# A change to a kernel

A Trainium2 kernel in raw Bass. Each change is traced through the code before it is run; then its result is given, and at the end why.

## The inputs

From the reference program:

~~~python
kernel_name = 'mk_flamingo_gated_d4_seqx_r8_97fbf6'
~~~

The reference program's inputs, by name, type and shape:

~~~text
x: float32 [2, 512, 128]
ctx_1024: float32 [2, 77, 128]
mask_1x1xSxS2_bk1: bool [1, 1, 512, 77]
mask_BxSx1_ik1: int32 [2, 512, 1]
g_xattn: float32 [4]
g_ffn: float32 [4]
L0_xattn_Wq: float32 [128, 128]
L0_xattn_Wk: float32 [128, 128]
L0_xattn_Wv: float32 [128, 128]
L0_xattn_Wp: float32 [128, 128]
L0_xattn_bp: float32 [128]
L0_xattn_lq1: float32 [4]
L0_xattn_lk1: float32 [4]
L0_xattn_lq2: float32 [4]
L0_xattn_lk2: float32 [4]
L0_xattn_subln_w: float32 [8]
L0_ffn_router_w: float32 [128, 8]
L0_ffn_w1: float32 [8, 128, 512]
L0_ffn_w2: float32 [8, 512, 128]
L1_xattn_Wq: float32 [128, 128]
L1_xattn_bq: float32 [128]
L1_xattn_Wk: float32 [128, 128]
L1_xattn_bk: float32 [128]
L1_xattn_Wv: float32 [128, 128]
L1_xattn_bv: float32 [128]
L1_xattn_Wo: float32 [128, 128]
L1_xattn_bo: float32 [128]
L1_ffn_W_r: float32 [128, 128]
L1_ffn_W_k: float32 [128, 128]
L1_ffn_W_v: float32 [128, 128]
L1_ffn_mu_r: float32 [128]
L1_ffn_mu_k: float32 [128]
L2_xattn_Wq: float32 [128, 128]
L2_xattn_bq: float32 [128]
L2_xattn_Wk: float32 [128, 128]
L2_xattn_bk: float32 [128]
L2_xattn_Wv: float32 [128, 128]
L2_xattn_bv: float32 [128]
L2_xattn_Wo: float32 [128, 128]
L2_xattn_bo: float32 [128]
L2_ffn_router_w: float32 [8, 128]
L2_ffn_router_bias: float32 [8]
L2_ffn_sw1: float32 [128, 256]
L2_ffn_sw3: float32 [128, 256]
L2_ffn_sw2: float32 [256, 128]
L2_ffn_ew1: float32 [8, 128, 128]
L2_ffn_ew2: float32 [8, 128, 128]
L3_xattn_Wq: float32 [128, 128]
L3_xattn_bq: float32 [128]
L3_xattn_Wk: float32 [128, 128]
L3_xattn_bk: float32 [128]
L3_xattn_Wv: float32 [128, 128]
L3_xattn_bv: float32 [128]
L3_xattn_Wo: float32 [128, 128]
L3_xattn_bo: float32 [128]
L3_ffn_mosa_router_w: float32 [128, 8]
L3_ffn_mosa_wqkv: float32 [128, 8, 192]
L3_ffn_mosa_wo: float32 [512, 128]
L3_ffn_dense_wqkv: float32 [128, 8, 192]
L3_ffn_dense_wo: float32 [512, 128]
~~~

## The kernel

This version passes the check below. Parts that the changes do not touch are left out, as marked.

~~~python
from contextlib import ExitStack
import numpy as np
import concourse.bass as bass
from concourse import mybir
F32 = mybir.dt.float32
I32 = mybir.dt.int32
U8 = mybir.dt.uint8
ALU = mybir.AluOpType
ACT = mybir.ActivationFunctionType
AX = mybir.AxisListType
D = 128
B = 2
T = 512
N = B * T
NT = N // 128
TB = T // 128
SK = 77
E = 8
CAP = N // E
F = 512
# ... lines 21 to 24 left out
ATTN = [dict(layer=0, nsub=4, nh=8, scale=0.5),
# ... lines 26 to 30 left out
KBANK = [4, 7, 6]
VBANK = [(6, 6), (2, 4), (2, 3)]
NG = 3
# ... lines 34 to 46 left out
NHD = 8
HP = 64
ROT = 32
SEL = T // 8
def made(b, s):
    return SPARSE.index((b, s)) + 1
PAIRS = B * NHD // 2
# ... lines 54 to 57 left out
TURNS = [(3,), (2,), (0, 1)]
NS = len(TURNS) * PAIRS
def tiles_done(n):
    r, i = divmod(n, len(TURNS))
    return TB * r + (1, 2, 4)[i]
RING = [("pair", 0), ("turn", 0), ("pair", 1)]
for _n in range(1, NS):
    RING.append(("turn", _n))
    if _n % 3 == 2 and _n // 3 + 2 < PAIRS:
        RING.append(("pair", _n // 3 + 2))
# ... lines 68 to 97 stand in the diff
DVE_CHUNKS = [None, (0,)]
ROW_BANKS, MAX_BANK, SUM_BANK, KEY_BANKS = (0, 1), 2, 3, (4, 5, 6, 7)
NU3 = 4
FIRST = dict(query=8, q_placed=8, scores=16, max=16, max_turned=8, added=8, turned_scores=48, exps=48, weighed=8,
             o_placed=8, turned_sums=8, taken=8, turned=2, att_done=2, projected=2, y_placed=2)
def signals(c):
    return dict(wide=1, keys=1, k_placed=1, values=B, v_placed=B)
# ... lines 105 to 115 left out
def columns(*widths):
    at, out = 0, {}
# ... lines 118 to 128 left out
COLS = columns(("g", 8), ("lq1", 4), ("lk1", 4), ("lq2", 4), ("lk2", 4), ("subln", 1), ("bp", 1),
# ... lines 130 to 157 left out
    one = np.repeat((r0[:, None, :, None] // SK == np.arange(3)), NG, 1)
# ... lines 159 to 182 left out
def build(nc, A, out):
    with ExitStack() as ctx:
        sems = {}
        def S(name):
            if name not in sems:
                sems[name] = ctx.enter_context(nc.semaphore(name))
            return sems[name]
        def sb(name, shape, dt=F32):
            return ctx.enter_context(nc.sbuf_tensor(name, shape, dt))
        PS = ctx.enter_context(nc.psum_tensor("PS", [128, 8, 512], F32))
# ... lines 193 to 204 left out
        wmoe = sb("wmoe", [128, 2 * E * F])
        w1 = wmoe[:, 0:E * F].rearrange("p (e f) -> p e f", e=E)
        w2 = wmoe[:, E * F:2 * E * F].rearrange("p (e c d) -> p e c d", e=E, c=4)
        sw13 = sb("sw13", [128, 2, 256])
        sw2 = sb("sw2", [128, 2, 128])
# ... lines 210 to 216 stand in the diff
        maskq = sb("maskq", [128, TB, SK], U8)
        mask3f = sb("mask3", [128, N])
        mask3 = mask3f[:].bitcast(I32)
# ... lines 220 to 222 left out
        def C3(name, p0=0, p=128):
            lo, hi = CONST3[name]
            return cst3[p0:p, lo:hi]
# ... lines 226 to 231 left out
        ident = C("ident")
# ... lines 233 to 236 left out
        tg = sb("tg", [128, 8])
# ... lines 238 to 245 left out
        WIDE = [None] + [keys[:, 1024 + 512 * n:1536 + 512 * n].rearrange("p (n f) -> p n f", n=2) for n in range(2)]
# ... lines 247 to 262 left out
        OT = sb("OT", [128, B, 2, T])
# ... lines 264 to 291 left out
        rt = sb("rt", [128, 10, 64])
        PX = [wmoe[:, 4 * T * n:4 * T * (n + 1)].rearrange("p (g t) -> p g t", g=4) for n in range(2)]
        mxn3 = wmoe[:, 13 * T:14 * T].rearrange("p (t r) -> p t r", t=TB)
# ... lines 295 to 301 stand in the diff
        AVT = wmoe[:, 8 * T:16 * T].rearrange("p (b n t) -> p b n t", b=B, n=4)
        GT = [sq[:, 0, :], sq[:, 1, :], xc[:, 0, :], xc[:, 1, :]]
        xg = att[:, 0, :]
        sqk = OT[0:64, 0]
        spv = OT[0:64, 1]
        spp = att[0:64, 1, :]
        spo = yb[0:64, 0, :]
        sdiff = yb[0:64, 1, :]
        sps = sb("sps", [64, 4, 8])
        trig = wa[0:32].rearrange("p n a d -> p n (a d)")
        places = wa[64:65].rearrange("p n a d -> p (n a d)")[:, 0:512]
        slot = sb("slot", [128, 4])
        spz = rt[:, 0:8, :].rearrange("p (q a) c -> p q (a c)", q=4)
# ... lines 315 to 321 stand in the diff
        block = ctx.enter_context(nc.Block())
        loads = [[("xT", x[:]), ("const", cst[:])],
                 [("wa0", wa0), ("ctx", ctxr[:]), ("cols", cols[:])],
                 [("rw0", rw0[:]), ("w1", wmoe[:, 0:E * F]), ("w2", wmoe[:, E * F:2 * E * F])],
# ... lines 326 to 334 left out
        def _(sp):
            for n, group in enumerate(loads):
# ... lines 337 to 346 left out
                for name, dst in group:
                    shape, src = dst.shape, A[name]
                    if len(shape) == 3:
                        src = src.rearrange("p (a b) -> p a b", a=shape[1])
                    elif len(shape) == 4:
                        src = src.rearrange("p (a b c) -> p a b c", a=shape[1], b=shape[2])
                    sp.dma_start(dst, src).then_inc(S(f"loaded_{n}"), 16)
# ... lines 354 to 376 left out
        xb = [x[:, b * T:(b + 1) * T] for b in range(B)]
        @block.tensor
        def _(pe):
            def mm(o, l, r, start=True, stop=True):
                return nc.tensor.matmul(o, l, r, start=start, stop=stop, skip_group_check=True)
            def keep_clock(bank, *widths):
                for w in widths:
                    mm(PS[:, bank, 0:w], ident, cst[:, 0:w])
# ... lines 385 to 417 left out
            def attention0():
# ... lines 419 to 421 left out
                def scores(u, half):
                    pe.wait_ge(S("st_q_placed"), u + 1)
                    if u or half:
                        pe.wait_ge(S("st_max"), 2 * u + half)
                    b, s = divmod(u, 4)
                    for t in (2 * half, 2 * half + 1):
                        for g in range(NG):
                            rows = slice(32 * g, 32 * g + 32)
                            last = mm(PS[:, g, t % 2 * 256:t % 2 * 256 + GK], QA0[rows, u, t * 128:(t + 1) * 128],
                                      KA0[rows, b, s, :])
                    last.then_inc(S("st_scores"), 1)
# ... lines 433 to 444 left out
                def weigh(u, c):
                    b, s = divmod(u, 4)
                    for g in range(NG):
                        m = chunk0(g, c)[1]
                        pe.wait_ge(S("st_exps"), 6 * u + 3 * c + g + 1)
                        last = mm(PS[32 * g:32 * g + 32, 6, :], VA0[0:m, b, s % 2, g, c, :], P0[3 * c + g][0:m, :],
                                  start=(c == 0), stop=(c == 1))
                    if c == 1:
                        last.then_inc(S("st_weighed"), 1)
# ... lines 454 to 459 left out
                def turn(b):
                    pe.wait_ge(S("l0_rms_done"), b + 1)
                    for t in range(TB):
                        last = nc.tensor.transpose(PS[:, 7, t * 128:(t + 1) * 128], ot0[:, b, t, 0:128], ident)
                    last.then_inc(S("st_turned"), 1)
# ... lines 465 to 547 left out
            def scores2(u, tiles):
# ... lines 549 to 555 left out
                width = c["rows"] // 4
# ... lines 557 to 562 left out
            def attention(a, i, w):
# ... lines 564 to 569 left out
                def turn_keys(u, *js):
# ... lines 571 to 578 left out
                    turned = lambda j, t: nc.tensor.transpose(
# ... lines 580 to 588 left out
                def weigh(u, j):
# ... lines 590 to 595 left out
                    width = 64 + nh
# ... lines 597 to 601 left out
                def turn(b):
                    pe.wait_ge(s_("o_taken"), nsub * (b + 1))
                    if b == 1:
                        pe.wait_ge(s_("y_placed"), 1)
                    for t in range(TB):
                        last = nc.tensor.transpose(PS[:, 7, t * 128:(t + 1) * 128], OT[:, b, 0, t * 128:(t + 1) * 128],
                                                   ident)
                    last.then_inc(s_("turned"), 1)
# ... lines 610 to 643 left out
            def attention3():
# ... lines 645 to 649 left out
                def scores(u, half):
                    b, s = divmod(u, 2)
                    pe.wait_ge(S("st_q_placed"), FIRST["q_placed"] + u + 1)
                    if u or half:
                        pe.wait_ge(S("st_max"), FIRST["max"] + 2 * u + half)
                    for t in (2 * half, 2 * half + 1):
                        for z in range(2):
                            rows = slice(64 * z, 64 * z + 64)
                            last = mm(PS[:, ROW_BANKS[z], t % 2 * 154:t % 2 * 154 + 154], QA[rows, u, t * 128:(t + 1) * 128],
                                      KD3[rows, b, s, :])
                    last.then_inc(S("st_scores"), 1)
# ... lines 661 to 676 left out
                def weigh(u):
                    b, s = divmod(u, 2)
                    pe.wait_ge(S("st_exps"), FIRST["exps"] + 2 * u + 2)
                    if u:
                        pe.wait_ge(S("st_taken"), FIRST["taken"] + u)
                    for g in range(4):
                        last = mm(PS[32 * g:32 * g + 32, SUM_BANK, :], va3[:, b, 4 * s + g, :], PX[u % 2][0:SK, g, :])
                    last.then_inc(S("st_weighed"), 1)
# ... lines 685 to 689 left out
                def turn(b):
                    pe.wait_ge(S("st_taken"), FIRST["taken"] + 2 * (b + 1))
                    if b == 0:
                        pe.wait_ge(S("st_added"), FIRST["added"] + NU3)
                    else:
                        pe.wait_ge(S("st_y_placed"), FIRST["y_placed"] + 1)
                    for t in range(TB):
                        last = nc.tensor.transpose(PS[:, MAX_BANK, t * 128:(t + 1) * 128], OT[:, b, 0, t * 128:(t + 1) * 128],
                                                   ident)
                    last.then_inc(S("st_turned"), 1)
                def project(b):
                    pe.wait_ge(S("st_att_done"), FIRST["att_done"] + b + 1)
# ... lines 702 to 715 left out
                for u in range(NU3):
# ... lines 717 to 725 left out
                    if u == 3:
                        turn(0)
                        keep_clock(ROW_BANKS[0], 512)
                        project(0)
                    weigh(u)
                ln_centre(7, 0)
                turn_sums(NU3 - 1)
                ln_variance(7, 0)
# ... lines 734 to 740 stand in the diff
                    if b == 0:
                        ln_centre(1, 1)
                    else:
                        ln_variance(1, 1)
                        keep_clock(2, 512, 512)
# ... lines 746 to 931 left out
            def final_layer():
                arrived(pe, "const3", "wd")
                def prepare(r):
                    b, p = divmod(r, 4)
                    at = ring_banks("pair", r).start
# ... lines 937 to 952 stand in the diff
                        pe.wait_ge(S("d_raw"), 2 * (n + 1))
                    else:
                        pe.wait_ge(S("d_exps"), 2 * tiles_done(n))
                def scores(n):
# ... lines 957 to 963 left out
                    at, to = ring_banks("turn", n).start, 0
# ... lines 965 to 970 left out
                def turn(n):
                    pe.wait_ge(S("d_exps"), 2 * tiles_done(n))
                    if n == 0:
                        pe.wait_ge(S("ln_h_1"), 8)
                        pe.wait_ge(S("sp_work"), 2)
                    else:
                        pe.wait_ge(S("d_turned"), n)
                    blocks = sum(t + 1 for t in TURNS[n % 3])
# ... lines 979 to 985 stand in the diff
                    b, p = divmod(r, 4)
                    pe.wait_ge(S("d_turned"), n + 1)
# ... lines 988 to 990 left out
                    parts = [(3, 4, 0, k, k * 128) for k in range(4)] if i == 0 else \
                        [(2, 3, 0, k, k * 128) for k in range(3)] if i == 1 else [(0, 2, 0, 0, 0), (1, 2, 0, 1, 256)]
                    for m, (t0, t1, _, k, at) in enumerate(parts):
                        for z in range(2):
                            hd = 2 * p + z
                            last = mm(PS[64 * z:64 * z + 64, 6, t0 * 128:t1 * 128], VD[b * TB + k][:, hd * 64:hd * 64 + 64],
                                      PTR[n % 2][:, z, at:at + (t1 - t0) * 128], start=(m == 0), stop=(m == len(parts) - 1))
# ... lines 998 to 1006 stand in the diff
                        pe.wait_ge(S("sp_taken"), made(b, "out1"))
                    elif s != "columns":
                        pe.wait_ge(S("sp_taken"), made(b, s) - 1)
                    heads = [slice(hd * 64, hd * 64 + 64) for hd in range(8)]
                    if s == "columns":
# ... lines 1012 to 1046 left out
                    elif s == "weights":
                        pe.wait_ge(S("sp_p"), b + 1)
# ... lines 1049 to 1057 left out
                    elif s == "y":
                        pe.wait_ge(S("d_normed"), NHD // 2 * (b + 1))
                        for q in range(4):
                            mm(PS[:, 7, :], wod[:, q, :], AVT[:, b, q, :], start=(q == 0), stop=False)
# ... lines 1062 to 1067 stand in the diff
                        pe.wait_ge(S("sp_htok"), 2)
                    elif before7[0] == "values":
                        pe.wait_ge(S("d_v_placed"), before7[1] + 1)
                    elif before7[0] == "spread":
                        pe.wait_ge(S("d_normed"), before7[1] + 1)
                    elif before7[1] == "y":
                        pe.wait_ge(S("x_ready_0"), 8)
                    else:
                        pe.wait_ge(S("sp_taken"), made(*before7))
# ... lines 1077 to 1080 left out
                def filler(f):
                    if f is None:
                        return
                    bank7_free(f)
                    kind, n = f
                    if kind == "values":
                        values(n, 7)
                    elif kind == "spread":
# ... lines 1089 to 1131 stand in the diff
            attention(1, 4, wa2)
            experts()
            attention3()
            final_layer()
        @block.scalar
        def _(act):
            A_ = nc.scalar.activation
            link = Chain(act, "act_own")
            def ln_squares(i, b):
                act.wait_ge(S(f"ln_centered_{b}"), i + 1)
                A_(sq[:, b, :], PS[:, centre_bank(i, b), :], ACT.Square).then_inc(S(f"ln_sq_{b}"), 1)
            def ln_root(i, b):
                act.wait_ge(S(f"ln_var_{b}"), i + 1)
                link(A_(xc[:, b, :], PS[:, spread_bank(i, b), :], ACT.Ln, bias=C("eps")))
                A_(xc[:, b, :], xc[:, b, :], ACT.Exp, scale=-0.5).then_inc(S(f"ln_rstd_{b}"), 1)
            def norm(i, b):
                ln_squares(i, b)
                ln_root(i, b)
# ... lines 1150 to 1154 left out
            def bias(name, s):
                at = COLS[name][0] - COLS["bq2"][0] + s
                return padded[:, at:at + 1]
            def context(a, kbias, kfunc, obias):
# ... lines 1159 to 1163 left out
                for s in range(nsub):
                    src = PS[:, KBANK[a], s * 154:s * 154 + 154]
                    dst = (kT if a == 1 else KA3)[:, s, :]
# ... lines 1167 to 1174 left out
                A_(tile, tile, ACT.Exp, scale=ATTN[1]["scale"]).then_inc(S("at_exps"), 1)
# ... lines 1176 to 1213 left out
            def attention3():
# ... lines 1215 to 1217 left out
                def weights(u):
                    act.wait_ge(S("st_turned_scores"), FIRST["turned_scores"] + u + 1)
                    for g in (0, 2):
                        A_(PX[u % 2][0:SK, g:g + 2, :], PS[0:SK, KEY_BANKS[g]:KEY_BANKS[g] + 2, :], ACT.Exp,
                           scale=ATTN[2]["scale"]).then_inc(S("st_exps"), 1)
                def sums(u):
# ... lines 1224 to 1238 left out
            def attention0():
# ... lines 1240 to 1242 left out
                def weights(u, c):
# ... lines 1244 to 1247 left out
                def root(b):
                    act.wait_ge(S("l0_rms_summed"), b + 1)
                    link(A_(rms[:, b, :], rms[:, b, :], ACT.Ln, scale=1.0 / 8.0, bias=C("eps")))
                    A_(rmsr[:, b, :, :], rms[:, b, :].rearrange("p (t n) -> p t n", t=TB), ACT.Exp,
                       scale=-0.5).then_inc(S("l0_rms_r"), 1)
# ... lines 1253 to 1266 left out
                def sums(u):
# ... lines 1268 to 1350 left out
            def experts():
                norm(5, 1)
                act.wait_ge(S("ex_logits"), 1)
                A_(rt[:, 0, :], PS[:, 6, 0:64], ACT.Sigmoid).then_inc(S("ex_sig"), 1)
# ... lines 1355 to 1363 left out
            def final_layer():
                def pair(r):
                    if r >= 2:
                        act.wait_ge(S("d_scores"), 2 * TB * (r - 1))
                    at = ring_banks("pair", r).start
                    for j in range(2):
                        act.wait_ge(S("d_pair"), 2 * r + j + 1)
                        A_(QK[r % 2][:, j, :], PS[:, at + j, :], ACT.Copy,
                           scale=(HP ** -0.5, 1.0)[j]).then_inc(S("d_raw"), 1)
# ... lines 1373 to 1378 stand in the diff
                def values(n, k, bank):
                    act.wait_ge(S("d_values"), k + 1)
                    nc.scalar.copy(VD[n], PS[:, bank, :]).then_inc(S("d_v_placed"), 1)
# ... lines 1382 to 1395 stand in the diff
                        to += (t + 1) * 128
                def turned(n):
                    act.wait_ge(S("d_groups"), n + 1)
                    if n >= 2:
                        act.wait_ge(S("d_weighed"), 2 * (n - 1))
                    width = 128 * sum(t + 1 for t in TURNS[n % 3])
                    nc.scalar.copy(PTR[n % 2][:, :, 0:width], PS[:, 4:6, 0:width]).then_inc(S("d_turned"), 1)
                def take(r):
                    b, q = divmod(r, 4)
                    act.wait_ge(S("d_weighed"), 6 * (r + 1))
                    nc.scalar.copy(AVT[:, b, q, :], PS[:, 6, :]).then_inc(S("d_taken"), 1)
                def sparse(b, s):
                    if s == "angles":
                        act.wait_ge(S("sp_product"), made(b, s))
                        nc.scalar.copy(places, PS[64:65, 7, :]).then_inc(S("sp_places"), 1)
                    elif s in ("gather", "v", "weights", "sums"):
                        out, p = {"gather": (xg, 128), "v": (spv[:, 0, :], 64), "weights": (spv[:, 1, :], 64),
                                  "sums": (spo, 64)}[s]
                        act.wait_ge(S("sp_product"), made(b, s))
                        nc.scalar.copy(out, PS[0:p, 7, :]).then_inc(S("sp_taken"), 1)
                    elif s == "qk":
                        act.wait_ge(S("sp_product"), made(b, s))
                        nc.scalar.copy(sqk[:, 0, :], PS[0:64, 7, :])
                        nc.scalar.copy(sqk[:, 1, :], PS[64:128, 7, :]).then_inc(S("sp_taken"), 1)
# ... lines 1420 to 1428 stand in the diff
                    if f[0] == "values":
                        values(f[1], f[1], 7)
# ... lines 1431 to 1455 stand in the diff
            attention0()
            moe()
# ... lines 1458 to 1463 left out
        def _(dve):
# ... lines 1465 to 1467 left out
                dve.wait_ge(S(f"ln_rstd_{b}"), i + 1)
                v.tensor_tensor(h[b], PS[:, centre_bank(i, b), :], xc[:, b, :], ALU.mult).then_inc(S(f"ln_h_{b}"), 1)
# ... lines 1470 to 1479 stand in the diff
            def context(a):
                c = ATTN[a]
                nh, chunks = c["nh"], c["chunks"]
                s_ = lambda n: S("at_" + n)
                if a == 2:
                    dve.wait_ge(S("l3_set"), 2)
                    for b in range(B):
                        dve.wait_ge(s_("values"), before(a, "values") + b + 1)
# ... lines 1488 to 1492 left out
                for b in range(B):
                    dve.wait_ge(s_("values"), before(a, "values") + b + 1)
                    for z in range(2):
# ... lines 1496 to 1500 left out
                        at = (n % 4) * 128 + z * 64
# ... lines 1502 to 1518 left out
            def attention(a, i, layer):
# ... lines 1520 to 1524 left out
                def take(u):
# ... lines 1526 to 1532 left out
                    dst = OT[:, b, 0, :].rearrange("p (t f) -> p t f", t=TB)[:, :, 64 * z:64 * z + 64]
# ... lines 1534 to 1567 left out
            def attention3():
                def maxima(u, half):
                    dve.wait_ge(S("st_scores"), FIRST["scores"] + 2 * u + half + 1)
                    for t in range(2):
                        last = v.tensor_reduce(
                            mxn3[:, 2 * half + t, :].rearrange("p (z i w) -> p z i w", z=2, w=32)[:, :, :, 16],
                            PS[:, ROW_BANKS[0]:ROW_BANKS[1] + 1, t * 154:t * 154 + 154]
                            .rearrange("p z (i k) -> p z i k", k=SK), AX.X, ALU.max, negate=True)
                    last.then_inc(S("st_max"), 1)
# ... lines 1577 to 1579 left out
                def take(u):
# ... lines 1581 to 1584 left out
                    dst = OT[:, b, 0, :].rearrange("p (t f) -> p t f", t=TB)[:, :, 64 * z:64 * z + 64]
# ... lines 1586 to 1614 left out
            def attention0():
                def keys(b):
                    for s in range(4):
                        at = (s % 2) * 154 + b * SK
# ... lines 1619 to 1623 left out
                def values():
                    dve.wait_ge(S("pool_set"), POOL_SET["first"])
                    vm = C("vmask0", CUT).rearrange("p (c f) -> p c f", c=2)
                    for b in range(B):
                        for c in range(2):
                            m = chunk0(0, c)[1]
                            at = (2 * b + c) * 128
                            src = PS[0:m, 6, at:at + 128].rearrange("p (z f) -> p z f", z=2)
# ... lines 1632 to 1637 left out
                def maxima(u, half):
                    dve.wait_ge(S("st_scores"), 2 * u + half + 1)
                    for t in range(2):
                        last = v.tensor_reduce(
                            mxn[:, 2 * half + t, :].rearrange("p (g r) -> p g r", r=32)[:, :, 12:15],
                            PS[:, 0:NG, t * 256:t * 256 + GK].rearrange("p g (i k) -> p g i k", k=SK),
                            AX.X, ALU.max, negate=True)
                    last.then_inc(S("st_max"), 1)
# ... lines 1646 to 1837 left out
            def experts():
# ... lines 1839 to 1866 left out
                for n in range(4, 20):
# ... lines 1868 to 1871 left out
                    for t in range(TB):
                        at = (b * TB + t) * 8 + e
# ... lines 1874 to 1879 left out
                for b in range(B):
                    dve.wait_ge(S("ex_whole"), b + 1)
                    v.scalar_tensor_tensor(xb[b], PS[:, b, :], tg[:, 6:7], xb[b], ALU.mult,
                                           ALU.add).then_inc(S(f"x_ready_{b}"), 1)
            def final_layer():
                v.memset(wk, 0.0).then_inc(S("sp_cleared"), 1)
                def maxima(n):
                    r, i = divmod(n, 3)
                    dve.wait_ge(S("d_scores"), 2 * tiles_done(n))
# ... lines 1889 to 1893 left out
                    else:
                        own = both[:, :, 0:384].rearrange("p z (c q) -> p z c q", c=3)[:, :, 0:3:2, :]
                        link(v.tensor_tensor(own, own,
                                             C3("causal").unsqueeze(1).unsqueeze(1).to_broadcast([128, 2, 2, 128]), ALU.add))
                    to = 0
                    for k, t in enumerate(TURNS[i]):
                        v.tensor_reduce(mxd[:, n % 2, k, :], both[:, :, to:to + (t + 1) * 128], AX.X, ALU.max,
                                        negate=True).then_inc(S("d_max"), 1)
                        to += (t + 1) * 128
# ... lines 1903 to 1924 stand in the diff
                    dve.wait_ge(S("d_taken"), r + 1)
                    v.tensor_tensor(AVT[:, b, q, :], AVT[:, b, q, :], PS[:, 7, :], ALU.mult).then_inc(S("d_normed"), 1)
                def top(n):
                    if n == 0:
                        dve.wait_ge(S("sp_work"), 2)
                    link(v.max(m8[:], wk))
                    link(v.match_replace(wk, m8[:], wk, -BIG))
                def one_hots(b, *tiles):
                    for t in tiles:
                        at = t * 16 + b * 8
                        v.tensor_tensor(OH[b][:, t, :].rearrange("p (h s) -> p h s", h=8),
                                        C3("iota64").unsqueeze(1).to_broadcast([128, 8, 64]),
                                        selT[:, 2, at:at + 8].unsqueeze(2).to_broadcast([128, 8, 64]),
                                        ALU.is_equal).then_inc(S(f"sp_G{b}"), 1)
                h64 = lambda t: t.rearrange("p (h s) -> p h s", h=8)
                def sparse(b, s):
                    def product():
                        dve.wait_ge(S("sp_product"), made(b, s))
                    if s == "columns":
# ... lines 1944 to 1953 left out
                        ins.then_inc(S("sp_taken"), 1)
                    elif s == "ranks":
                        product()
                        v.tensor_tensor(selT[:, 2, :], PS[:, 7, 0:64], selT[:, 0, :], ALU.mult).then_inc(S("sp_taken"), 1)
                        dve.wait_ge(S("sp_taken"), made(b, s))
# ... lines 1959 to 1962 left out
                        v.tensor_copy(trig[:, 1, :], PS[32:64, 7, :]).then_inc(S("sp_taken"), 1)
                    elif s == "slots":
                        product()
                        v.tensor_copy(slot[:], PS[:, 7, 0:4]).then_inc(S("sp_taken"), 1)
                        dve.wait_ge(S("sp_taken"), made(b, s))
                        for q in range(4):
                            v.tensor_scalar(GT[q], pool_iota[:, 512:1024], slot[:, q:q + 1], None, ALU.is_equal)
                    elif s == "swapped":
# ... lines 1971 to 1973 left out
                        ins.then_inc(S("sp_taken"), 1)
                    elif s == "qk":
                        dve.wait_ge(S("sp_taken"), made(b, s))
# ... lines 1977 to 1980 left out
                    elif s == "scores":
                        product()
                        v.tensor_tensor(h64(sdiff), h64(PS[0:64, 7, :]),
                                        C3("causal", 0, 64)[:, 0:64].unsqueeze(1).to_broadcast([64, 8, 64]),
                                        ALU.add).then_inc(S("sp_taken"), 1)
                        dve.wait_ge(S("sp_taken"), made(b, s))
                        link(v.tensor_reduce(sps[:, 1, :], h64(sdiff), AX.X, ALU.max))
                        v.tensor_tensor(h64(sdiff), h64(sdiff), sps[:, 1, :].unsqueeze(2).to_broadcast([64, 8, 64]),
                                        ALU.subtract).then_inc(S("sp_diff"), 1)
                    elif s == "weights":
                        dve.wait_ge(S("sp_p"), b + 1)
# ... lines 1992 to 1995 left out
                    elif s in ("out0", "out1"):
                        a = int(s[-1])
                        product()
                        for z in range(2):
                            ins = v.tensor_tensor(
                                spz[64 * z:64 * z + 64, 2 * a:2 * a + 2, :],
                                PS[0:64, 7, :].rearrange("p (c z d) -> p c z d", c=2, z=2)[:, :, z, :],
                                sps[:, 3, 4 * a:4 * a + 4].rearrange("p (c z) -> p c z", c=2)[:, :, z].unsqueeze(2)
# ... lines 2004 to 2012 stand in the diff
                    if f[0] == "spread":
                        norm(f[1])
# ... lines 2015 to 2043 stand in the diff
                to = wqk0[:, n].rearrange("p (s g r) -> p s g r", s=4, g=NG)
                of = wa0[:, n].rearrange("p (s r) -> p s r", s=4)
                v.tensor_copy(to[:, :, 0:2, 0:12], of[:, :, 0:24].rearrange("p s (g r) -> p s g r", g=2)).then_inc(S("l0_widened"), 1)
                v.tensor_copy(to[:, :, 2, 0:8], of[:, :, 24:32]).then_inc(S("l0_widened"), 1)
# ... lines 2048 to 2063 left out
        def _(pool):
            g = nc.gpsimd
            def widen(a):
                arrived(pool, f"wa{ATTN[a]['layer']}")
                pool.wait_ge(S("wide_cleared"), 1)
                for n in range(2):
                    to = WIDE[a][:, n, :].rearrange("p (r w) -> p r w", w=32)
                    last = g.tensor_copy(to[:, :, 0:16], wa[:, a + 1, n, :].rearrange("p (r w) -> p r w", w=16))
                last.then_inc(S("at_wide"), 1)
            def build(b):
                if b == 0:
                    pool.wait_ge(S("at_k_placed"), 1)
                for s in range(ATTN[1]["nsub"]):
                    g.tensor_tensor(KA[1][:, b, s, :].rearrange("p (i k) -> p i k", k=SK),
                                    kT[:, s, b * SK:(b + 1) * SK].unsqueeze(1).to_broadcast([128, 2, SK]),
                                    C("kmaskp").unsqueeze(2).to_broadcast([128, 2, SK]), ALU.mult).then_inc(S("at_k_built"), 1)
            def build3():
                pool.wait_ge(S("at_k_placed"), 2)
                for b in range(B):
                    for s in range(2):
                        g.tensor_tensor(KD3[:, b, s, :].rearrange("p (i k) -> p i k", k=SK),
                                        KA3[:, s, b * SK:(b + 1) * SK].unsqueeze(1).to_broadcast([128, 2, SK]),
                                        C("kmaskh").unsqueeze(2).to_broadcast([128, 2, SK]), ALU.mult).then_inc(S("l3_set"), 1)
                pool.wait_ge(S("l3_set"), 2 + 4)
                g.tensor_scalar(KA3, KA3, C("kone3"), None, ALU.add).then_inc(S("l3_set"), 1)
            def differences():
                for u in range(B * ATTN[1]["nsub"]):
                    for t in range(TB):
                        tile = WQS[u % 2][:, t, :].rearrange("p (n k) -> p n k", k=SK)
                        pool.wait_ge(S("at_max_taken"), TB * u + t + 1)
                        g.tensor_tensor(tile, tile, mx[:, t % 2, :].unsqueeze(2).to_broadcast([128, 8, SK]),
                                        ALU.subtract).then_inc(S("at_pool_diffs"), 1)
            def final_layer():
                def first_keys():
                    keys_, turned = QK[0][:, 1, :], SW[0][:, 1, :]
# ... lines 2099 to 2105 stand in the diff
                    table = lambda name: C3(name).unsqueeze(1).to_broadcast([128, 2, T])
                    pool.wait_ge(S(f"d_moved_{r % 2}"), 64 * ((r + r % 2) // 2))
                    g.tensor_tensor(turned, turned, table("ropes"), ALU.mult).then_inc(S("d_roped"), 1)
                    g.tensor_tensor(qk, qk, table("ropec"), ALU.mult).then_inc(S("d_roped"), 1)
                    pool.wait_ge(S("d_roped"), 3 * r + 1)
                    g.tensor_tensor(qk, qk, turned, ALU.add).then_inc(S("d_roped"), 1)
# ... lines 2112 to 2152 left out
            g.tensor_copy(mask3f[:], mask3).then_inc(S("pool_set"), 1)
            for z in range(2):
                pool.wait_ge(S("pool_set"), POOL_SET["mask3"] + z)
                g.memset(den[64 * z + ROT:64 * z + 64], 0.0).then_inc(S("pool_set"), 1)
# ... lines 2157 to 2161 left out
def layout(i):
    f = np.float32
    A = {}
# ... lines 2165 to 2178 left out
    A["ew2"] = i["L2_ffn_ew2"].transpose(1, 0, 2).reshape(128, -1)
    swapped = np.r_[ROT // 2:ROT, 0:ROT // 2]
    w = i["L3_ffn_dense_wqkv"]
# ... lines 2182 to 2189 stand in the diff
    A["wm"] = pack(*(t for n in range(8) for t in (q[:, n], k[:, n], q[:, n][:, swapped], k[:, n][:, swapped], v[:, n])))
    A["wod"] = i["L3_ffn_dense_wo"].reshape(4, 128, D).transpose(1, 0, 2).reshape(128, -1)
    A["wom"] = i["L3_ffn_mosa_wo"].reshape(8, 64, D).transpose(1, 0, 2).reshape(64, -1)
# ... lines 2193 to 2215 left out
def kernel(**inputs):
# ... lines 2217 to 2220 left out
    A = {k: nc.dram_tensor(k + "_dram", a.shape, mybir.dt.from_np(a.dtype), kind="ExternalInput").ap()
# ... lines 2222 to 2227 left out
~~~

## The check

Each version is built for the chip and then run in the instruction-level simulator with its race detector on. The run must end, and the outputs must be finite and agree with the reference within bounds. A version can fail by a data race, a semaphore race, a deadlock, NaN or inf, wrong values, a read of memory that it has not written, or a refusal by the build. The simulator fills memory that was never written with NaN and refuses most reads of bytes that still belong to an earlier tile.

## Change 1, to the kernel above

~~~diff
--- before.py
+++ after.py
@@ -68,30 +68,30 @@
 def ring_banks(kind, n):
     at = 2 * (RING.index((kind, n)) % 2)
     return slice(at, at + 2)
-FILL = {1: (("values", 4), None, None),
-        2: (("values", 5), None, None),
-        3: (("values", 6), None, None),
-        4: (("values", 7), None, ("spread", 0)),
-        5: ((0, "columns"), None, None),
-        6: ((0, "ranks"), None, None),
-        7: (None, None, ("spread", 1)),
-        8: ((0, "gather"), (0, "angles"), None),
-        9: ((0, "slots"), (0, "swapped"), None),
-        10: ((0, "qk"), (0, "v"), ("spread", 2)),
-        11: ((0, "scores"), None, None),
+LAST_BANK = ring_banks("turn", NS - 2).start
+FILL = {2: (("values", 4), None, None),
+        3: (("values", 5), None, None),
+        5: ((0, "columns"), None, ("spread", 0)),
+        6: ((0, "ranks"), ("values", 6), None),
+        7: (("values", 7), None, None),
+        8: ((0, "gather"), None, ("spread", 1)),
+        9: ((0, "angles"), None, (0, "swapped")),
+        10: ((0, "qk"), (0, "slots"), (0, "v")),
+        11: ((0, "scores"), None, ("spread", 2)),
         12: ((0, "weights"), (1, "gather"), None),
-        13: ((0, "sums"), (1, "angles"), ("spread", 3)),
-        14: ((0, "out0"), (0, "out1"), None),
-        15: ((0, "y"), None, None),
-        16: ((1, "slots"), (1, "swapped"), ("spread", 4)),
-        17: ((1, "qk"), (1, "v"), None),
-        18: ((1, "scores"), None, None),
-        19: ((1, "weights"), None, ("spread", 5)),
-        20: ((1, "sums"), None, None),
-        21: ((1, "out0"), (1, "out1"), None),
-        22: (None, None, ("spread", 6))}
+        13: ((0, "sums"), (1, "angles"), None),
+        14: ((0, "out0"), ("spread", 3), None),
+        15: ((0, "out1"), (1, "swapped"), None),
+        16: ((1, "qk"), (1, "v"), None),
+        17: ((1, "scores"), None, ("spread", 4)),
+        18: ((1, "weights"), (0, "y"), None),
+        19: ((1, "slots"), (1, "sums"), None),
+        20: ((1, "out0"), None, ("spread", 5)),
+        21: ((1, "out1"), None, None),
+        23: (("spread", 6), None, None)}
+SOFT = {11: 0, 17: 1}
 SPARSE = [f for n in sorted(FILL) for f in FILL[n] if f and f[0] in range(B) and f[1] != "y"]
-BANK7 = [("tokens", 1)] + [f for n in sorted(FILL) for f in FILL[n] if f] + [("spread", 7), (1, "y")]
+BANK7 = [("tokens", 1)] + [f for n in sorted(FILL) for f in FILL[n] if f] + [("spread", 7)]
 def fill(n, k):
     return FILL.get(n, (None, None, None))[k]
 TURNED_BANK = [None, (4, 5, 7, 5, 7)]
@@ -210,7 +210,7 @@
         wlate = sb("wlate", [128, 3 * 512 + 512])
         ew1 = wlate[:, 0:1024].rearrange("p (e f) -> p e f", e=E)
         ew2 = wlate[:, 1024:2048].rearrange("p (e f) -> p e f", e=E)
-        wd = sb("wd", [128, 3 * 512 + 512])
+        wd = sb("wd", [128, 2 * 512 + 256 + 512])
         wm = wlate
         wod = sb("wod", [128, 4, 128])
         wom = sb("wom", [64, 8, 128])
@@ -295,7 +295,8 @@
         oT3 = wmoe[:, 14 * T:15 * T]
         rec3 = sb("rec3", [128, TB, 4])
         QK = [wmoe[:, r * 2 * T:(r + 1) * 2 * T].rearrange("p (j t) -> p j t", j=2) for r in range(2)]
-        PR = [wmoe[:, (2 + r) * 2 * T:(3 + r) * 2 * T].rearrange("p (z t) -> p z t", z=2) for r in range(2)]
+        PR = [wmoe[:, (2 + r) * 2 * T:(3 + r) * 2 * T].rearrange("p (z t) -> p z t", z=2) for r in range(2)] + \
+             [mask3f[:].rearrange("p (z t) -> p z t", z=2)]
         PTR = [PTB[:, 2 * r:2 * r + 2] for r in range(2)]
         SW = [den[:, 2 * r:2 * r + 2] for r in range(2)]
         OH = [PT, PTB[:, 4:8]]
@@ -315,7 +316,6 @@
         mxd = sb("mxd", [128, 2, 2, 2])
         recd = sb("recd", [128, TB, 2])
         dend = pool_iota[:, 0:16].rearrange("p (r t z) -> p r t z", r=2, t=TB)
-        wide = sw13[:].rearrange("p a t -> p (a t)")
         wk = yb[0:40, 0, :]
         m8 = sb("m8", [40, 8])
         selT = sb("selT", [128, 3, 64])
@@ -734,7 +734,6 @@
                 turn(1)
                 keep_clock(KEY_BANKS[0], 512)
                 project(1)
-                pe.wait_ge(S("st_y_placed"), FIRST["y_placed"] + B)
             def moe():
                 arrived(pe, "rw0")
                 for b in range(B):
@@ -937,16 +936,17 @@
                     if r > 0:
                         ring_free(("pair", r))
                     for j in range(2):
-                        mm(PS[:, at + j, :], wd[:, p * 384 + j * 128:p * 384 + (j + 1) * 128], h[b]).then_inc(S("d_pair"), 1)
+                        mm(PS[:, at + j, :], wd[:, p * 256 + j * 128:p * 256 + (j + 1) * 128], h[b]).then_inc(S("d_pair"), 1)
                 def router(b):
                     mm(PS[0:8, (7, 5)[b], :], rw0[:, 16:24], h[b]).then_inc(S("sp_router"), 1)
+                def tokens(b):
                     for t in range(TB):
                         last = nc.tensor.transpose(PS[:, 6 + b, t * 128:(t + 1) * 128], h[b][:, t * 128:(t + 1) * 128],
                                                    ident)
                     last.then_inc(S("sp_tokens"), 1)
                 def values(n, bank):
                     b, t = divmod(n, TB)
-                    mm(PS[:, bank, :], h[b][:, t * 128:(t + 1) * 128], wd[:, 1536:2048]).then_inc(S("d_values"), 1)
+                    mm(PS[:, bank, :], h[b][:, t * 128:(t + 1) * 128], wd[:, 1280:1792]).then_inc(S("d_values"), 1)
                 def ring_free(what):
                     kind, n = RING[RING.index(what) - 2]
                     if kind == "pair":
@@ -979,7 +979,7 @@
                     for z in range(2):
                         for c in range(blocks):
                             last = nc.tensor.transpose(PS[:, 4 + z, c * 128:(c + 1) * 128],
-                                                       PR[n % 2][:, z, c * 128:(c + 1) * 128], ident)
+                                                       PR[n % 3][:, z, c * 128:(c + 1) * 128], ident)
                     last.then_inc(S("d_groups"), 1)
                 def weigh(n):
                     r, i = divmod(n, 3)
@@ -998,9 +998,10 @@
                             if m == len(parts) - 1:
                                 last.then_inc(S("d_weighed"), 1)
                 def spread(r):
-                    pe.wait_ge(S("d_wide"), r + 1)
+                    pe.wait_ge(S("d_shares"), r + 1)
                     for t in range(TB):
-                        last = nc.tensor.transpose(PS[:, 7, t * 128:(t + 1) * 128], wide[:, t * 128:(t + 1) * 128], ident)
+                        last = nc.tensor.transpose(PS[:, 7, t * 128:(t + 1) * 128].rearrange("p (z f) -> p z f", z=2),
+                                                   recd[:, t, :].unsqueeze(2).to_broadcast([128, 2, 64]), ident)
                     last.then_inc(S("d_spread"), 1)
                 def sparse(b, s):
                     if s == "y":
@@ -1062,6 +1063,17 @@
                         for q in range(4):
                             last = mm(PS[:, 7, :], spz[:, q, :], GT[q], start=False, stop=(q == 3))
                     last.then_inc(S("last_y" if s == "y" else "sp_product"), 1)
+                def last_sparse():
+                    pe.wait_ge(S("sp_taken"), made(1, "out1"))
+                    pe.wait_ge(S("d_exps"), 2 * tiles_done(NS - 2))
+                    for q in range(4):
+                        mm(PS[:, LAST_BANK, :], spz[:, q, :], GT[q], start=(q == 0), stop=False)
+                def last_dense(*pairs):
+                    for q in pairs:
+                        pe.wait_ge(S("d_normed"), NHD // 2 + q + 1)
+                        last = mm(PS[:, LAST_BANK, :], wod[:, q, :], AVT[:, 1, q, :], start=False, stop=(q == 3))
+                    if q == 3:
+                        last.then_inc(S("last_y"), 1)
                 def bank7_free(f):
                     before7 = BANK7[BANK7.index(f) - 1]
                     if before7[0] == "tokens":
@@ -1089,43 +1101,48 @@
                         spread(n)
                     else:
                         sparse(*f)
-                keep_clock(3, 512, 512)
                 pe.wait_ge(S("ln_h_0"), 8)
                 prepare(0)
-                mm(PS[:, 2, :], wd[:, 256:384], h[0]).then_inc(S("d_swapped"), 1)
+                pe.wait_ge(S("st_y_placed"), FIRST["y_placed"] + B)
+                for j in (1, 0):
+                    mm(PS[:, 2 + j, :], wd[:, 1024 + j * 128:1152 + j * 128], h[0]).then_inc(S("d_swapped"), 1)
+                prepare(1)
                 ln_centre(7, 1)
                 router(0)
                 ln_variance(7, 1)
+                scores(0)
+                tokens(0)
                 pe.wait_ge(S("sp_work"), 1)
                 values(1, 7)
                 pe.wait_ge(S("sp_htok"), 1)
                 values(0, 6)
-                keep_clock(3, 512, 512)
-                pe.wait_ge(S("d_swap"), 4)
-                scores(0)
+                scores(1)
                 pe.wait_ge(S("d_v_placed"), 2)
                 values(2, 6)
+                values(3, 7)
                 pe.wait_ge(S("ln_h_1"), 8)
-                values(3, 7)
-                prepare(1)
+                router(1)
                 pe.wait_ge(S("d_v_placed"), TB)
-                router(1)
-                for n in range(NS):
+                tokens(1)
+                for n in range(1, NS + 1):
                     if n + 1 < NS:
                         scores(n + 1)
                     if n == 3:
                         arrived(pe, "wm", "wod", "wom")
                     filler(fill(n, 0))
-                    turn(n)
+                    turn(n - 1)
                     filler(fill(n, 1))
-                    if n > 0:
-                        weigh(n - 1)
+                    if n == NS - 1:
+                        last_sparse()
+                    if n > 1:
+                        weigh(n - 2)
                     filler(fill(n, 2))
                     if n % 3 == 1 and n // 3 + 2 < PAIRS:
                         prepare(n // 3 + 2)
+                last_dense(0, 1, 2)
                 weigh(NS - 1)
                 filler(("spread", PAIRS - 1))
-                filler((1, "y"))
+                last_dense(3)
             attention0()
             moe()
             between()
@@ -1373,6 +1390,7 @@
                 def router(b):
                     act.wait_ge(S("sp_router"), b + 1)
                     nc.scalar.copy(wk[32 * b:32 * b + 8, :], PS[0:8, (7, 5)[b], :]).then_inc(S("sp_work"), 1)
+                def tokens(b):
                     act.wait_ge(S("sp_tokens"), b + 1)
                     nc.scalar.copy(htok[:, b * TB:(b + 1) * TB, :],
                                    PS[:, 6 + b, :].rearrange("p (t f) -> p t f", t=TB)).then_inc(S("sp_htok"), 1)
@@ -1382,14 +1400,14 @@
                 def exps(n):
                     r, i = divmod(n, 3)
                     to = 0
-                    if n >= 2:
-                        act.wait_ge(S("d_groups"), n - 1)
+                    if n >= 3:
+                        act.wait_ge(S("d_groups"), n - 2)
                     if r >= 2 and i == 0:
-                        act.wait_ge(S("d_wide"), r - 1)
+                        act.wait_ge(S("d_shares"), r - 1)
                     act.wait_ge(S("d_max"), tiles_done(n))
                     for k, t in enumerate(TURNS[i]):
                         for z in range(2):
-                            A_(PR[n % 2][:, z, to:to + (t + 1) * 128],
+                            A_(PR[n % 3][:, z, to:to + (t + 1) * 128],
                                PS[:, ring_banks("turn", n).start + z, to:to + (t + 1) * 128], ACT.Exp,
                                bias=mxd[:, n % 2, k, z:z + 1],
                                accum_out=dend[:, r % 2, t, z:z + 1]).then_inc(S("d_exps"), 1)
@@ -1420,9 +1438,9 @@
                     elif s == "swapped":
                         act.wait_ge(S("sp_product"), made(b, s))
                         A_(sps[:, 0, :], PS[64:128, 7, 0:8], ACT.Exp, scale=-1.0).then_inc(S("sp_gate"), 1)
-                    elif s == "scores":
-                        act.wait_ge(S("sp_diff"), b + 1)
-                        A_(spp, sdiff, ACT.Exp, scale=HP ** -0.5).then_inc(S("sp_p"), 1)
+                def soft(b):
+                    act.wait_ge(S("sp_diff"), b + 1)
+                    A_(spp, sdiff, ACT.Exp, scale=HP ** -0.5).then_inc(S("sp_p"), 1)
                 def filler(f):
                     if f is None or f[0] == "spread":
                         return
@@ -1431,25 +1449,31 @@
                     else:
                         sparse(*f)
                 pair(0)
-                norm(7, 1)
+                pair(1)
+                ln_squares(7, 1)
                 act.wait_ge(S("sp_cleared"), 1)
                 router(0)
+                ln_root(7, 1)
+                tokens(0)
                 values(1, 0, 7)
+                exps(0)
                 values(0, 1, 6)
                 values(2, 2, 6)
-                exps(0)
+                exps(1)
                 values(3, 3, 7)
-                pair(1)
                 router(1)
-                for n in range(NS):
+                tokens(1)
+                for n in range(1, NS + 1):
                     filler(fill(n, 0))
-                    turned(n)
+                    turned(n - 1)
                     filler(fill(n, 1))
                     if n + 1 < NS:
                         exps(n + 1)
-                    if n % 3 == 0 and n > 0:
+                    if n % 3 == 1 and n > 3:
                         take(n // 3 - 1)
                     filler(fill(n, 2))
+                    if n in SOFT:
+                        soft(SOFT[n])
                     if n % 3 == 1 and n // 3 + 2 < PAIRS:
                         pair(n // 3 + 2)
                 take(PAIRS - 1)
@@ -1470,10 +1494,6 @@
             def layernorm(i):
                 for b in range(B):
                     ln_scale(i, b)
-            def widen(dst, src, width):
-                n = src.shape[2]
-                return v.tensor_copy(dst.rearrange("p (t n w) -> p t n w", t=TB, n=n),
-                                     src.unsqueeze(3).to_broadcast([128, TB, n, width]))
             def residual(b, gate):
                 v.scalar_tensor_tensor(xb[b], yb[:, b, :], tg[:, gate:gate + 1], xb[b], ALU.mult,
                                        ALU.add).then_inc(S(f"x_ready_{b}"), 1)
@@ -1903,22 +1923,20 @@
                 def rope_queries():
                     first = QK[0][:, 0, :]
                     dve.wait_ge(S("pool_set"), POOL_SET["last"])
-                    dve.wait_ge(S("d_swapped"), 1)
-                    for j in range(4):
-                        v.scalar_tensor_tensor(SW[0][64 * (j % 2):64 * (j % 2) + ROT, j // 2, :], PS[32 * j:32 * j + 32, 2, :],
-                                               HP ** -0.5 if j < 2 else 1.0, C3("ropes", 0, 32), ALU.mult,
-                                               ALU.mult).then_inc(S("d_swap"), 1)
                     dve.wait_ge(S("d_raw"), 1)
                     v.tensor_tensor(first, first, C3("ropec"), ALU.mult).then_inc(S("d_first"), 1)
+                    for n, j in enumerate((1, 0)):
+                        dve.wait_ge(S("d_swapped"), n + 1)
+                        v.scalar_tensor_tensor(SW[0][:, j, :], PS[:, 2 + j, :], (HP ** -0.5, 1.0)[j], C3("ropes"), ALU.mult,
+                                               ALU.mult).then_inc(S("d_swap"), 1)
                     dve.wait_ge(S("d_first"), 1)
-                    dve.wait_ge(S("d_swap"), 4)
+                    dve.wait_ge(S("d_swap"), 2)
                     v.tensor_tensor(first, first, SW[0][:, 0, :], ALU.add).then_inc(S("d_first"), 1)
                 def recip(r):
                     dve.wait_ge(S("d_exps"), 2 * TB * (r + 1))
                     if r > 0:
                         dve.wait_ge(S("d_spread"), r)
-                    link(v.reciprocal(recd[:], dend[:, r % 2]))
-                    widen(wide, recd[:], 64).then_inc(S("d_wide"), 1)
+                    v.reciprocal(recd[:], dend[:, r % 2]).then_inc(S("d_shares"), 1)
                 def norm(r):
                     b, q = divmod(r, 4)
                     dve.wait_ge(S("d_spread"), r + 1)
@@ -2004,9 +2022,11 @@
                                 .to_broadcast([64, 2, 128]), ALU.mult)
                         ins.then_inc(S("sp_taken"), 1)
                     elif s == "y":
-                        dve.wait_ge(S("last_y"), b + 1)
-                        v.scalar_tensor_tensor(xb[b], PS[:, 7, :], tg[:, 7:8], xb[b], ALU.mult,
-                                               ALU.add).then_inc(S(f"x_ready_{b}"), 1)
+                        last_add(b, 7)
+                def last_add(b, bank):
+                    dve.wait_ge(S("last_y"), b + 1)
+                    v.scalar_tensor_tensor(xb[b], PS[:, bank, :], tg[:, 7:8], xb[b], ALU.mult,
+                                           ALU.add).then_inc(S(f"x_ready_{b}"), 1)
                 def filler(f):
                     if f is None or f[0] == "values":
                         return
@@ -2015,29 +2035,28 @@
                     else:
                         sparse(*f)
                 rope_queries()
+                maxima(0)
                 ln_scale(7, 1)
-                maxima(0)
-                for n in range(2):
-                    top(n)
-                for n in range(NS):
+                maxima(1)
+                for n in range(1, NS + 1):
                     if n + 1 < NS:
                         maxima(n + 1)
                     filler(fill(n, 0))
                     filler(fill(n, 1))
-                    if n % 3 == 0 and n > 0:
+                    if n % 3 == 0:
                         recip(n // 3 - 1)
-                    for k in ((2, 3), (4,), (5,), (6,), (7,))[n] if n < 5 else ():
-                        top(k)
+                    if n <= 4:
+                        top(2 * n - 2)
+                        top(2 * n - 1)
                     if n == 4:
                         v.tensor_scalar(wk, wk, -BIG, None, ALU.is_equal).then_inc(S("sp_selected"), 1)
-                    if 6 <= n <= 7:
-                        one_hots(0, 2 * n - 12, 2 * n - 11)
+                    if n == 7:
+                        one_hots(0, 0, 1, 2, 3)
                     if 8 <= n <= 11:
                         one_hots(1, n - 8)
                     filler(fill(n, 2))
-                recip(PAIRS - 1)
                 norm(PAIRS - 1)
-                sparse(1, "y")
+                last_add(1, LAST_BANK)
             link(v.memset(wqk0[:], 0.0))
             arrived(dve, "wa0")
             for n in range(2):
@@ -2099,7 +2118,7 @@
                     pool.wait_ge(S("d_raw"), 2)
                     g.tensor_tensor(keys_, keys_, C3("ropec"), ALU.mult).then_inc(S("d_roped"), 1)
                     pool.wait_ge(S("d_roped"), 1)
-                    pool.wait_ge(S("d_swap"), 4)
+                    pool.wait_ge(S("d_swap"), 1)
                     g.tensor_tensor(keys_, keys_, turned, ALU.add).then_inc(S("d_roped"), 1)
                 def rope(r):
                     qk, turned = QK[r % 2], SW[r % 2]
@@ -2182,8 +2201,9 @@
     q, k, v = w[:, :, 0:HP], w[:, :, HP:2 * HP], w[:, :, 2 * HP:]
     parts = []
     for p in range(0, NHD, 2):
-        parts += [q[:, p], q[:, p + 1], k[:, p], k[:, p + 1], q[:, p][:, swapped], q[:, p + 1][:, swapped],
-                  k[:, p][:, swapped], k[:, p + 1][:, swapped]]
+        parts += [q[:, p], q[:, p + 1], k[:, p], k[:, p + 1]]
+    for t in (q, k):
+        parts += [c for p in range(2) for c in (t[:, p][:, swapped], t[:, p][:, ROT:])]
     A["wd"] = pack(*parts, v.reshape(D, -1))
     w = i["L3_ffn_mosa_wqkv"]
     q, k, v = w[:, :, 0:HP], w[:, :, HP:2 * HP], w[:, :, 2 * HP:]
~~~

### Trace

**1. Hunks.**
- `FILL` reordered, slots shifted by one; `LAST_BANK`, `SOFT` new; `(1,"y")` leaves `BANK7`.
- `wd` 2048 → 1792 columns; `PR` gains `mask3f`; `wide` and `widen` go.
- The PE `st_y_placed` wait moves from the end of `attention3` into `final_layer`.
- PE: `prepare` width 256; `router`/`tokens` split; `turn` uses `PR[n % 3]`; `spread` transposes `recd` broadcast; `last_sparse`/`last_dense`; new prologue and loop 1..24.
- ACT: split `tokens`, `exps` waits, `soft`, prologue, loop.
- DVE: `rope_queries`, `recip`, `last_add`, prologue, loop, `top`/`one_hots` timing.
- Pool: `d_swap` 4 → 1. Host: `wd` packing.

**2. Packing.** Four pairs give 4·256 = 1024 columns. Then q gives 2·(32+32) = 128 at 1024, k gives 128 at 1152, and v gives 512 at 1280. The total 1792 equals `2 * 512 + 256 + 512`. `wd[:, 1024 + j * 128:...]` selects q for j=0 and k for j=1; `wd[:, 1280:1792]` is v. The extra 32 rows per head are finite. They must be multiplied by zero in `ropes`; that table's rows are left out. `rope` already multiplies all 128 rows by it.

**3. First swap.** PE writes k to bank 3 and then q to bank 2. DVE handles j=1 on `d_swapped` 1 and j=0 on 2. Is Pool's `d_swap` 1 enough? It reads `SW[0][:, 1, :]`, which is the first increment, so yes. DVE still waits for `POOL_SET["last"]`, so the `den` memset precedes the full-height write. May `scores(0)` overwrite banks 2/3 too early, with its `d_swap` wait removed? It reads the roped query, whose final add follows `d_swap` 2. Its own waits are left out, but the earlier `d_swap` wait never covered that final add, so a `d_first` wait has to be among them.

**4. Moved `st_y_placed` wait.** `prepare(0)` now writes banks 0/1 before it. `project`'s bank is left out. `turn(1)` into `MAX_BANK` = 2 waits for the first placement, which points to bank 2. The wait now stands directly before the writes of banks 3 and 2.

**5. Ring banks.** RING is P0,T0,P1,T1,T2,P2,T3,... T0 is at index 1 (banks 2/3), P1 at 2 (banks 0/1), T1 at 3 (banks 2/3). `prepare(1)` waits for `d_raw` 2. `scores(1)` waits for `d_exps` of T0. At n=1 `scores(2)` precedes `prepare(2)`, matching RING; at n=16 `scores(17)` precedes `prepare(7)`. T22 has index 22+8 = 30, so `LAST_BANK` = 0. T23 uses banks 2/3.

**6. LayerNorm (7,1) banks.** Do `prepare(1)`, `scores(1)` or `values(3, 7)` hit its centre or spread bank before `ln_h_1` 8? The bank functions are left out. `turn(0)` writes banks 4/5 and waits for `ln_h_1` 8, and the old prologue used 2, 3, 6 and 7 before that wait. So 4/5 are the likely LayerNorm banks; `router(1)` in bank 5 comes after the wait.

**7. Prologue cycle check.** PE: router(0), variance, scores(0), tokens(0), values(1,7), values(0,6), scores(1), values(2,6), values(3,7). ACT: `ln_squares`, router(0), `ln_root`, tokens(0), values on `d_values` 1, exps(0), values 2 and 3, exps(1), values 4. DVE: maxima(0), `ln_scale`, maxima(1). `values(1, 7)` waits for `sp_work` 1, `values(0, 6)` for `sp_htok` 1, `scores(1)` for exps(0). All of these come earlier on ACT, so no cycle forms. `tokens(1)` in bank 7 waits for `d_v_placed` 4.

**8. `mxd` reuse.** `maxima(n)` overwrites what exps(n-2) reads. Does moving `scores(2)` ahead of `turn(0)` remove the order? `scores(1)` already waited for exps(0). For T4, two back is P2, but `scores(3)` waited for exps(2). T5 waits for T3, and T21 for T19. The order holds.

**9. `PR` and `PTR`.** `exps(n)` waits for `d_groups` n-2, so `turn(n-3)` is complete. exps(2) is the first writer of `mask3f` in `final_layer`, after DVE has finished attention3 in its strict FIFO; the mask's reader is left out. `turned(2)` at n=3 waits for `d_weighed` 2, from `weigh(0)` at n=2. `turned(23)` at n=24 feeds `weigh(23)`.

**10. Shares.** `recip(0)` at n=3 needs `d_exps` 8, from exps(2) at n=1. Spread 0 is at n=5, and `recip(1)` at n=6 needs `d_spread` 1. The last are `recip(6)` at 21, spread 6 at 23, `recip(7)` at 24. exps(6) at n=5 needs `d_shares` 1. `take(0)` at n=4 needs `d_weighed` 6, from `weigh(2)` at n=4; `take(6)` at n=22 needs 42, from `weigh(20)`. `norm(3)` at 14 follows `take(3)` at 13.

**11. Broadcast transpose.** `recd[:, t, :]` widened to [128,2,64] and transposed gives row 64z+f, column query: the layout `wide` gave. Operand and output both have 128 free elements and stay fp32. The Trainium skill does not say whether a zero step is refused there; it describes operands as free step/count pairs with dim 0 as partition.

**12. Sparse chain.** `made` follows the new order, and each non-`y` step but `columns` waits for its predecessor. For b=0: gather 8, angles 9, swapped 9, qk, slots and v 10, scores 11, `soft(0)` 11, weights 12. Angles is read by both ACT (`places`) and DVE; can swapped overwrite bank 7 first? Formerly spread 3 followed (1,angles), so the left-out lines of `bank7_free` must already cover ACT's read. `top` runs 0..7 by n=4, `columns` is at 5; `one_hots(0, ...)` at 7 precedes gather at 8.

**13. Batch 1 beside (0,y).** (1,swapped) to (1,weights) now precede (0,y) at 18. `GT` is rewritten by (1,slots) at 19, after `last_add(0, 7)` has waited for `last_y` 1. `spz` is rewritten at 20. `spv`, `sps` and `places` for b=0 are finished by out1 at 15. The destination of `swapped` is left out; an alias with `spz` would matter. GT is excluded, since the old b=0 order built it before swapped and needed it later. `soft(1)` at 17 follows `sp_diff` 2.

**14. Tail.** `last_sparse` at n=23 waits for `made(1,"out1")` and `d_exps` 60. exps(22) was issued at n=21, so bank 0 is free. The out1 increment comes from DVE after the `GT` writes. `last_dense(0,1,2)` needs `d_normed` 7, given by spread 6 at n=23. `take(7)` then `norm(7)` gives 8. `last_y` gets one increment, at q=3. No later `start=True` touches bank 0.

**15. Weighing.** No printed line gives a fault. The riskiest new access is `last_sparse` into bank 0, closed by `pe.wait_ge(S("d_exps"), 2 * tiles_done(NS - 2))`. Residual risks are the zero-step transpose, the `ropes` rows, and left-out aliases. The forecast is a pass.

Verdict before the run: it passes the check (chance of passing: 77 in 100).

### Result

The version was refused by the build.

~~~text
AssertionError: matmul: the stationary operand (lhsT) lowers to [[8, 128], [1, 2], [0, 64]], which must be a [K, M] pattern with exactly one free dimension (got 3 dims including the partition dim); slice or rearrange lhsT so its free dims merge (the compiler back end: "RHS AP can only have one free dimension")
  line 1152, in _: final_layer()
  line 1139, in final_layer: filler(fill(n, 2))
  line 1101, in filler: spread(n)
  line 1003, in spread: last = nc.tensor.transpose(PS[:, 7, t * 128:(t + 1) * 128].rearrange("p (z f) -> p z f", z=2),
~~~

## Trying a fix

The build refuses the stationary operand of a matmul: `[[8, 128], [1, 2], [0, 64]]`. Here 8 is the row of `recd` (`TB` * 2), 128 its partitions, `[1, 2]` the two values of `z`, and `[0, 64]` the broadcast. Steps 1 and 0 cannot merge, so two free dimensions remain where one is allowed. The change set this off in `spread` by feeding `recd[:, t, :].unsqueeze(2)` in place of the dense `wide`. Step 11 suspected the zero step, not the second dimension. A repair must supply one free dimension without bringing `wide` back: one product with `ident` per `z`, 64 columns into partitions 64z to 64z+63, the output shape `weigh` already uses. The other new stationary operands printed, of `wd`, `spz`, `wod`, `h` and `PR`, are single-run slices.

~~~diff
--- before.py
+++ after.py
@@ -1001,6 +1001,7 @@
                     pe.wait_ge(S("d_shares"), r + 1)
                     for t in range(TB):
-                        last = nc.tensor.transpose(PS[:, 7, t * 128:(t + 1) * 128].rearrange("p (z f) -> p z f", z=2),
-                                                   recd[:, t, :].unsqueeze(2).to_broadcast([128, 2, 64]), ident)
+                        for z in range(2):
+                            last = mm(PS[64 * z:64 * z + 64, 7, t * 128:(t + 1) * 128],
+                                      recd[:, t, z:z + 1].to_broadcast([128, 64]), ident)
                     last.then_inc(S("d_spread"), 1)
                 def sparse(b, s):
~~~

Each operand now lowers to 128 partitions and one free dimension of 64 at step 0. Multiplying by `ident` puts the reciprocal of (t, z) in rows 64z+f, as `norm` expects. Eight matmuls replace four transposes, but `d_spread` still rises once, on the last. Each group is a single matmul, so its start flag disturbs no open sum among these eight. A refusal of step 0, or a later ordering fault that the build refusal hid, remains possible. Chance of passing: 77 in 100.

The patched version passed the check.

The run confirms that the build takes the patched operand: one free dimension is legal even at step 0. Nothing hidden behind the refusal showed in the check; the patched version was not run on a chip. The patch cures the fault and keeps `recd`, the dropped `widen` copy and the new schedule. It gives up the four transposes for eight products with `ident`. A transpose per `z` of the same operand is another candidate, untried.

## Why change 1 failed

In a transpose the data is the stationary operand: the Trainium skill's TensorE page, "TensorE: Matmul & The Clock Gate", writes it as `out = in.T @ identity`. The rule that decides comes from the build's message and concerns the number of free dimensions of that operand. Before the change `widen` had already spread the reciprocals into plain columns, so `spread` read 128 contiguous elements of `wide` at a time.

On a chip. The build refuses this version, so no program exists and nothing reaches a chip.

The trace in hindsight. Step 11 reached the right operand and asked the wrong question. It checked that "Operand and output both have 128 free elements" and left open only whether "a zero step is refused there". It never wrote out the lowered pattern. The patched version answers its open question for a plain matmul: a stationary operand with a zero step over a single free dimension passes.

The printed code gave a warning. Other printed transposes feed one contiguous run, such as `PR[n % 3][:, z, c * 128:(c + 1) * 128]` and `h[b][:, t * 128:(t + 1) * 128]`.

Step 15 listed the transpose as a residual risk but named `last_sparse` as the riskiest access. Its sentence "No printed line gives a fault" is false: the refused `spread` line is printed in the diff. The numbers recounted in steps 5 and 14 for the ring, `d_exps` 60 and `d_normed` 7 hold, and the patched version passed with those accesses unchanged.

To carry over. When a change feeds a broadcast, sliced or rearranged view to a matmul's lhsT or to a transpose's input, write out its step/count pairs and check that the free dimensions merge into one; a matching element count is not enough.
